# A change to a kernel

A Trainium2 kernel in raw Bass. Each change is traced through the code before it is run; then its result is given, and at the end why.

## The inputs

The reference program's inputs, by name, type and shape:

~~~text
x: float32 [3125, 256]
src: int32 [53125]
dst: int32 [53125]
edge_type_200: int32 [53125]
edge_weight: float32 [53125]
L0_gnn_Ws: float32 [4, 256, 64]
L0_gnn_bs: float32 [4, 64]
L0_gnn_aw: float32 [4, 129]
L0_gnn_ab: float32 [4]
L0_ffn_gate_w: float32 [256, 16]
L0_ffn_gate_b: float32 [16]
L0_ffn_w1: float32 [16, 256, 512]
L0_ffn_w2: float32 [16, 256, 512]
L0_ffn_w3: float32 [16, 512, 256]
L1_gnn_rel_emb: float32 [200, 256]
L1_gnn_weight_neighbor: float32 [256, 256]
L1_gnn_a: float32 [768, 1]
L1_gnn_W3: float32 [768, 768]
L1_gnn_loop_weight: float32 [256, 256]
L1_gnn_evolve_loop_weight: float32 [256, 256]
L1_ffn_attention_mask: float32 [8, 1, 1, 256]
L1_ffn_wr: float32 [256, 1]
L1_ffn_br: float32 [1]
L1_ffn_w1: float32 [256, 1024]
L1_ffn_b1: float32 [1024]
L1_ffn_w2: float32 [1024, 256]
L1_ffn_b2: float32 [256]
~~~

## The kernel

This version passes the check below. Parts that the changes do not touch are left out, as marked.

~~~python
from contextlib import ExitStack
import numpy as np
import concourse.bass as bass
from concourse import mybir
F32 = mybir.dt.float32
I32 = mybir.dt.int32
BF16 = mybir.dt.bfloat16
ALU = mybir.AluOpType
ACT = mybir.ActivationFunctionType
AX = mybir.AxisListType
P = 128
DEPTH = 4
TPG = 4
TPUS = (1, 2)
class Chain:
    def __init__(self, eng, sem):
        self.eng, self.sem, self.n, self.i, self.per = eng, sem, 0, None, 0
    def value(self):
        return self.n if self.i is None else self.i * self.per + (self.n - self.start * self.per)
    def link(self, ins):
        ins.then_inc(self.sem, 1)
        self.n += 1
        self.eng.wait_ge(self.sem, self.value())
    def enter(self, i, per, start=0):
        self.i, self.per, self.at, self.start = i, per, self.n, start
    def leave(self, end):
        assert self.n - self.at == self.per, (self.n - self.at, self.per)
        self.n, self.i = self.at + self.per * (end - self.start), None
def build(nc, a, out):
    N, D = a["x"].shape
    E = a["src"].shape[0]
    NT = -(-N // P)
    LAST = N - (NT - 1) * P
    EP = next(p for p in range(P, 0, -1) if E % p == 0)
    EC = E // EP
    H, _, O = a["L0_gnn_Ws"].shape
    R = a["L1_gnn_rel_emb"].shape[0]
    NE, _, FH = a["L0_ffn_w1"].shape
    FF = a["L1_ffn_w1"].shape[1]
    KD = D // P
    MT = (2 * N + NE * (P - 1)) // P
    MT += -MT % DEPTH
    W0 = D + 2 * H
    A0 = D + H
    W1 = D + 2
    T1 = 3 * D + 2
    A1 = D + R
    CH = 5
    NCH = NT // CH
    SELECTED = max(1, N // 2) - 1
    assert NT % CH == 0 and D == 2 * P and H * O == D and R > P
    ctx = ExitStack()
    def dram(name, shape, dt):
        return nc.dram_tensor(name, shape, dt).ap()
    table0 = dram("table0", (NT * P, A0), F32)
# ... lines 56 to 62 stand in the diff
        return c.enter_context(nc.psum_tensor(name, shape, F32))
    phase_sems = []
    def sem(name):
        phase_sems.append(nc.alloc_semaphore(name=name))
        return phase_sems[-1]
    def end_phase():
        nc.clear_and_free_semaphores(list(phase_sems))
        phase_sems.clear()
        nc.all_engine_barrier()
    X = sb("X", [P, NT, D])
    wcol = sb("wcol", [P, 3 * KD])
    relT = sb("relT", [P, KD, R])
    wts = sb("wts", [P, 2, NT])
    slot_row = sb("slot_row", [P, 2, MT], I32)
    unit_tile = [sb(f"unit_tile{l}", [P, 512 // TPUS[l]], I32) for l in range(2)]
    ident = sb("ident", [P, P])
    ident_b = sb("ident_b", [P, P], BF16)
    own = [sb(f"own{l}", [P, NT, h, 3], BF16) for l, h in enumerate((H, 1))]
    own_f = [sb(f"own_f{l}", [P, 2, NT, h]) for l, h in enumerate((H, 1))]
    iota = sb("iota", [P, R])
    ones = sb("ones", [P, P])
    before = sb("before", [P, P])
    padrow = sb("padrow", [P, NT])
# ... lines 86 to 88 left out
    norm_of = sb("norm_of", [P, 4, NT])
    turn = {e: ctx.enter_context(nc.semaphore(f"turn_{e}")) for e in ("pool", "dve", "act", "sp", "pe")}
    def hold(eng, name):
        eng.sem_inc(turn[name], 1)
    def ring(G, depth):
        def pipeline(eng, ahead, behind, step, besides=()):
            for s in range(-ahead, depth):
                step(s, None)
            at = 1
            for turns, beside in besides:
                with eng.Fori(at, at + turns) as q:
                    for r in range(depth):
                        step(None, (q, r))
                        beside(q, r)
                at += turns
            with eng.Fori(at, G // depth - 1) as q:
# ... lines 105 to 129 left out
    def ready_table(act, func):
        nc.scalar.activation(cell[:, :], eps[:, :], func)
# ... lines 132 to 137 left out
    class Dense:
        def __init__(self, tag, c, width):
# ... lines 140 to 145 left out
            self.spread, self.std, self.normed, self.turned, self.copied, self.product, self.used = (
                sem(tag + "_" + n) for n in ("spread", "std", "normed", "turned", "copied", "product", "used"))
        LINKS = 7
        def variance(self, link, t0, n):
            v = nc.vector
            at = bass.ds(t0, n)
            mean, gap, var = (norm_of[:, j, at] for j in range(3))
            even_mean, even_var, odd_mean, odd_var = (sixes[:, at, j] for j in (1, 2, 4, 5))
            link(v.tensor_tensor(mean, even_mean, odd_mean, ALU.add))
            link(v.tensor_scalar(mean, mean, 0.5, None, ALU.mult))
            link(v.tensor_tensor(gap, even_mean, odd_mean, ALU.subtract))
            link(v.tensor_tensor(gap, gap, gap, ALU.mult))
            link(v.tensor_tensor(var, even_var, odd_var, ALU.add))
            v.scalar_tensor_tensor(var, gap, D / 4.0, var, ALU.mult, ALU.add).then_inc(self.spread, 1)
        def inverse(self, dve, link, i, t0, n):
            at = bass.ds(t0, n)
            dve.wait_ge(self.std, i + 1)
            hold(dve, "dve")
            link(nc.vector.reciprocal(norm_of[:, 3, at], norm_of[:, 2, at]))
        def moments(self, dve, link, i, t0, n):
            self.variance(link, t0, n)
            self.inverse(dve, link, i, t0, n)
        def shift(self, t0, n):
            at = bass.ds(t0, n)
            return nc.vector.scalar_tensor_tensor(norm_of[:, 1, at], norm_of[:, 0, at], -1.0, norm_of[:, 3, at],
                                                  ALU.mult, ALU.mult)
        def scalar_std(self, act, i, t0, n):
# ... lines 173 to 175 left out
            nc.scalar.activation(var, var, ACT.Sqrt, bias=eps[:, :], scale=1.0 / D).then_inc(self.std, 1)
        def normalised(self, dst, t):
            return nc.vector.tensor_scalar(dst, X[:, bass.ds(t, 1), :].rearrange("p a d -> p (a d)"),
                                           norm_of[:, 0, bass.ds(t, 1)], norm_of[:, 3, bass.ds(t, 1)],
                                           ALU.subtract, ALU.mult)
        def norm(self, dve, at):
# ... lines 182 to 185 left out
            self.normalised(self.xn[:, r, :], t).then_inc(self.normed, 1)
        def scaled(self, act, at):
# ... lines 188 to 191 left out
            nc.scalar.activation(self.xn[:, r, :], X[:, bass.ds(t, 1), :].rearrange("p a d -> p (a d)"), ACT.Identity,
                                 bias=norm_of[:, 1, bass.ds(t, 1)], scale=norm_of[:, 3, bass.ds(t, 1)])\
                .then_inc(self.normed, 1)
        def transposes(self, pe, at):
            t, q, r = at
            pe.wait_ge(self.normed, t + 1)
            bank(pe, self.copied, at)
            for j in range(KD):
                ins = pe.transpose(self.psT[:, r % 2, j * P:(j + 1) * P], self.xn[:, r, j * P:(j + 1) * P],
                                   ident[:, :])
            ins.then_inc(self.turned, 1)
        def copy(self, act, at):
            t, q, r = at
            act.wait_ge(self.turned, t + 1)
            self.back(act, self.product, t, CH)
            nc.scalar.activation(self.xT[:, r, :, :],
                                 self.psT[:, r % 2, 0:D].rearrange("p (a b) -> p a b", a=KD),
                                 ACT.Copy).then_inc(self.copied, 1)
        def products(self, pe, at, weight):
            t, q, r = at
            pe.wait_ge(self.copied, t + 1)
            bank(pe, self.used, at)
            for j in range(KD):
                ins = pe.matmul(self.psF[:, r % 2, 0:self.width], self.xT[:, r, j, :],
                                weight[:, j, 0:self.width], start=(j == 0), stop=(j == KD - 1))
            ins.then_inc(self.product, 1)
# ... lines 218 to 228 left out
        def run_dve(self, dve, use):
            def step(s, dyn):
                soon, now = (self.locate(s, dyn, d) for d in (2, 0))
                if soon is not None:
                    self.norm(dve, soon)
                if now is not None:
                    dve.wait_ge(self.product, now[0] + 1)
                    use(now)
            self.pipeline(dve, 2, 0, step)
    class Sort:
        def __init__(self, tag, c, rows, cols, buckets, unit, units, oh=None, run=None, psum=None):
# ... lines 240 to 247 left out
            self.totals, self.sums = sem(tag + "_totals"), sem(tag + "_sums")
        def tensor(self, pe):
            pe.wait_ge(self.totals, 1)
# ... lines 251 to 253 left out
        def vector(self, dve, link, bucket, tile_of_unit, where, parts, placed):
            B, rows, cols, v = self.B, self.rows, self.cols, nc.vector
            oh, run, s, si = self.oh, self.run, self.small, self.smalli
            full = [rows, B, cols]
# ... lines 258 to 293 left out
    CB = 25
    NBLK = EC // CB
    NB = NT + 1
    CK = 8
    PIECE = 4096
    COLS = 4 * CK
    ROWS = -(-(EP * CB + NT * 2 * (CK - 1)) // COLS)
    SROWS = ROWS + -ROWS % 16
    KC = COLS // CK
# ... lines 303 to 307 left out
    ST = [g * TPG for g in GROUPS]
    UNITS_L = [s // u for s, u in zip(ST, TPUS)]
    FIELDS = (2, 2)
# ... lines 311 to 317 left out
    unumber = sb("unumber", [P, 4])
# ... lines 319 to 333 left out
    class EdgeSort:
# ... lines 335 to 342 left out
            self.base = sb(tag + "base", [EP, NBLK, NB], c=c)
            self.pos = sb(tag + "pos", [EP, 3, EC], I32, c=c)
            self.chunk = sb(tag + "chunk", [P, NBLK, KC], I32, c=c)
            self.small = sb(tag + "small", [P, 6, NB], c=c)
# ... lines 347 to 351 left out
            self.totals, self.counted = sem(tag + "totals"), sem(tag + "counted")
# ... lines 353 to 355 left out
                sem(tag + n) for n in ("addressed", "unit_ready", "unit_turned", "unit_kept"))
# ... lines 357 to 359 left out
                sem(tag + n) for n in ("marked", "put", "kept", "landed", "merged", "turned"))
# ... lines 361 to 396 left out
        def views(self, work):
# ... lines 398 to 401 left out
            else:
                spare = [work[:, j * nn:(j + 1) * nn] for j in range(6)]
                keep = [self.kept_numbers[:, j * nn:(j + 1) * nn] for j in range(4)]
# ... lines 405 to 413 left out
        def starts(self, link, work, total, earlier):
# ... lines 415 to 418 left out
            ahead = by_bucket(flat[7])
# ... lines 420 to 438 left out
            base = self.base[:, :, :]
            level = base.rearrange("p k b -> p (k b)")
# ... lines 441 to 454 left out
        def chunks(self, link, work):
# ... lines 456 to 458 left out
            moved = by_bucket(flat[6])
# ... lines 460 to 465 left out
            full = [P, NBLK, KC, NB]
# ... lines 467 to 472 left out
        def unit_starts(self, link, work):
            v, s = nc.vector, self.small
            nu = 4 // self.tpu
            few = [P, nu, NT]
# ... lines 477 to 481 left out
        def select(self, link, k, n, chosen, hot=None):
            v = nc.vector
            at, blocks = slice(k * CB, (k + n) * CB), slice(k, k + n)
            full = [EP, n, NB, CB]
# ... lines 486 to 510 left out
        def mark(self, dve, link, k, rows, cols, moved):
# ... lines 512 to 516 left out
            full = [EP, CB, ROWS]
# ... lines 518 to 523 left out
            full = [EP, CB, COLS]
# ... lines 525 to 557 left out
        def keep(self, act, k, psum, ordered):
            act.wait_ge(self.put, k + 1)
            nc.scalar.activation(ordered[0:ROWS, k, :, :],
                                 psum[0:ROWS, 0:self.nf * COLS].rearrange("p (f c) -> p c f", f=self.nf),
                                 ACT.Copy).then_inc(self.kept, 1)
# ... lines 563 to 593 left out
        def turn(self, pe, lines, banks):
            self.whole(pe)
            pe.wait_ge(self.kept, NBLK)
            for f in range(self.nf):
                for g in range(TILES // P):
                    ins = pe.transpose(banks[f][:, g * P:(g + 1) * P],
                                       lines[:, g, :].rearrange("p (e f) -> p e f", f=self.nf)[:, :, f], ident[:, :])
                ins.then_inc(self.turned, 1)
# ... lines 602 to 659 left out
        rows = work[0:EP, 0:2 * CB * ROWS].rearrange("p (k c r) -> p k c r", k=2, c=CB)
        moved = work[0:EP, 2 * CB * ROWS:].rearrange("p (k c f j) -> p k c f j", k=2, c=CB, f=FIELDS[0])
# ... lines 662 to 674 left out
        chain = sem("chain1")
        dn = Dense("ln0", c, W0)
# ... lines 677 to 681 left out
        wloaded, wready, fready, fstored = sem("wloaded"), sem("wready"), sem("fready"), [sem(f"fst{r}") for r in range(CH)]
# ... lines 683 to 816 left out
            def _(act):
                act.wait_ge(consts, 16)
                ready_table(act, ACT.Sqrt)
                act.wait_ge(blank_set, 2)
                for k in range(NBLK):
                    es.keep(act, k, psS[:, 2, :], ordered)
                dn.run_act(act)
            @block.tensor
            def _(pe):
                pe.wait_ge(consts, 16)
                pe.wait_ge(es.totals, 1)
                es.count(pe, psS[:, 0, :], psS[:, 1, :])
                for k in range(NBLK):
                    es.place(pe, k, rows, moved, psS[:, 2, :])
                    if k == 3:
                        es.turn_units(pe, psS[:, 0, :])
                pe.wait_ge(wready, 2)
                dn.run_pe(pe, wcat)
                es.turn(pe, lines, banks)
# ... lines 836 to 840 left out
        rows = sb(tag + "rows", [P, DEPTH, TPG, width + (R // 2 if l else 0)], c=c)
# ... lines 842 to 853 left out
        S = {n: sem(tag + n) for n in names}
# ... lines 855 to 862 left out
        chain = sem(tag + "chain")
# ... lines 864 to 1031 left out
    with ExitStack() as c2:
# ... lines 1033 to 1073 left out
                v.tensor_scalar(s, s, -1.0 / 20.0, 0.0, ALU.mult, ALU.min).then_inc(S["score"], 1)
# ... lines 1075 to 1159 left out
        with ExitStack() as c:
# ... lines 1161 to 1216 left out
                def _(pool):
                    nc.gpsimd.memset(zero[:, 0, :], 0.0).then_inc(zset, 1)
                    nc.gpsimd.iota(srt.unumber[:, :], [[1, MT]], base=0, channel_multiplier=0,
                                   allow_small_or_imprecise_dtypes=True).then_inc(zset, 1)
                    nc.gpsimd.iota(spare_row[:, :], [[P, MT]], base=(2 * NT + 1) * P, channel_multiplier=1,
                                   allow_small_or_imprecise_dtypes=True).then_inc(zset, 1)
# ... lines 1223 to 1369 left out
            with ExitStack() as cc:
# ... lines 1371 to 1419 left out
                with nc.Block() as block:
                    @block.sync
                    def _(sp):
                        def step(s, dyn):
                            t, q, r = locate(s, dyn, 0)
                            back(sp, S["h2"], t, WD)
                            hold(sp, "sp")
                            e = sp.value_load(texp[0:1, bass.ds(t, 1)], min_val=0, max_val=NE - 1)
                            for w, d in ((w1s, a["L0_ffn_w1"]), (w2s, a["L0_ffn_w2"]), (w3s, a["L0_ffn_w3"])):
                                if w is w3s:
                                    back(sp, S["y"], t, WD)
                                sp.dma_start(w[r], d[bass.ds(e, 1), :, :]
                                             .rearrange("e (j p) n -> p (e j) n", p=P)).then_inc(wland[r], 16)
                        pipeline(sp, 0, 0, step)
                        es1.load(sp, (lines1,))
                        es1.store_rows(sp, rowb1)
                    @block.gpsimd
                    def _(pool):
                        for s in range(1 - DEPTH, MT + 2):
# ... lines 1439 to 1448 left out
                            if s >= 2:
                                t = s - 2
                                pool.wait_ge(S["y_copied"], t + 1)
                                pool.indirect_dma_start(
                                    out=chosen_d,
                                    out_offset=bass.IndirectOffsetOnAxis(ap=slot_row[:, 1, t:t + 1], axis=0),
# ... lines 1455 to 1561 left out
    with ExitStack() as c4:
# ... lines 1563 to 1565 left out
        with ExitStack() as c:
            wl = sb("wl", [P, KD, 2 * D], c=c)
            with ExitStack() as cc:
# ... lines 1569 to 1580 left out
                wloaded, wready, chain = sem("w4_loaded"), sem("w4_ready"), sem("chain4")
                rel_p, high_ready, mid_ready = (sem("f4_" + n) for n in ("rel_product", "high", "mid"))
                fready, fstored = sem("f4_ready"), [sem(f"f4st{r}") for r in range(CH)]
                moved = sem("norm_moved")
                LEAD = CH + 3
                with nc.Block() as block:
# ... lines 1587 to 1608 left out
                    def _(pool):
                        for i in range(NCH):
                            pool.wait_ge(token_land[i], 32)
                            pool.sem_inc(token_have, 1)
                    @block.vector
                    def _(dve):
                        v = nc.vector
                        ch = Chain(dve, chain)
# ... lines 1617 to 1634 left out
                        def mix(t, j):
                            xt, row = (m[:, t, :] for m in (X, token_rows[j]))
# ... lines 1637 to 1718 left out
                    def _(pe):
                        pe.wait_ge(wloaded, 16)
# ... lines 1721 to 1740 left out
            inverse = sb("inverse", [P, 2, TPG], c=c)
# ... lines 1742 to 1746 left out
            def l1_counts(act, at, rows, oh, S):
                g, q, r = at
                counts = rows[:, r, :, :].bitcast(BF16)
                act.wait_ge(S["counted"], g)
                hold(act, "act")
                for t in range(TPG):
                    ins = nc.scalar.activation(away[:, t, :], iota_b[:, :], ACT.Abs, scale=-1.0,
                                               bias=etype1[:, bass.ds(g * TPG + t, 1)])
# ... lines 1755 to 1757 left out
                nc.scalar.activation(counts[:, :, T1:T1 + R], away[:, :, :], ACT.Relu, scale=-1.0, bias=ones[:, 0:1])\
                    .then_inc(S["counted"], 1)
            def l1_own(dve, v, at, rows, psA, sc, S, fetched):
                g, q, r = at
                dve.wait_ge(S["own_e"], g + 1)
                v.tensor_reduce(mine[:, r % 2, :], psA[:, r % 2, 0:TPG * 3].rearrange("p (t j) -> p t j", t=TPG),
                                AX.X, ALU.add).then_inc(S["own_used"], 1)
            def l1_pair(dve, v, at, rows, psA, sc, S, fetched):
# ... lines 1766 to 1769 left out
                v.tensor_tensor(s, rows[:, r, :, 0:1], mine[:, r % 2, :].unsqueeze(2), ALU.add).then_inc(own_summed, 1)
# ... lines 1771 to 1775 left out
            def l1_shift(dve, v, at, rows, psA, sc, S, fetched):
# ... lines 1777 to 1779 left out
                v.tensor_tensor(s, s, s, ALU.subtract).then_inc(S["score"], 1)
            def l1_exp(act, at, rows, psA, sc, S):
                g, q, r = at
                act.wait_ge(S["score"], g + 1)
                nc.scalar.activation(sc[:, r % 2, :, :], sc[:, r % 2, :, :], ACT.Exp).then_inc(S["weight"], 1)
            def l1_inverse(dve, v, at, rows, psA, sc, oh, S):
# ... lines 1786 to 1789 left out
                v.reciprocal(inverse[:, r % 2, :], sc[:, r % 2, :, 0]).then_inc(tail, 1)
# ... lines 1791 to 1804 left out
            def l1_act_beside(q, r):
# ... lines 1806 to 1811 left out
                if r == 2:
                    act.wait_ge(looped, q)
                    hold(act, "act")
                    act.activation(tile, psL[:, :], ACT.Copy).then_inc(loop_kept, 1)
# ... lines 1816 to 1824 left out
            def l1_sync(sp, S):
                sp.wait_ge(S["acc_zero"], 2)
                sp.sem_inc(loop_kept, 1)
            def l1_product(pe, out, oh, rows, r, t, start, stop):
                lhs, row = oh[:, r, t, :], rows[:, r, t, :].bitcast(BF16)
# ... lines 1830 to 1836 left out
        with ExitStack() as c:
# ... lines 1838 to 1843 left out
            chain, updated = sem("chain5"), sem("updated")
# ... lines 1845 to 1847 left out
            with nc.Block() as block:
                @block.vector
                def _(dve):
                    v = nc.vector
                    link = Chain(dve, chain).link
                    def update(s, dyn):
# ... lines 1854 to 1856 left out
                        xt, agg, excess, evolved = (m.rearrange("p a w -> p (a w)") for m in (
# ... lines 1858 to 1860 left out
                        v.scalar_tensor_tensor(xt, excess, deg[:, 1, at], evolved, ALU.mult, ALU.add).then_inc(looped, 1)
# ... lines 1862 to 1869 left out
                        v.scalar_tensor_tensor(xt, upd[:, r, :], 0.0, xt, ALU.max, ALU.add).then_inc(updated, 1)
# ... lines 1871 to 1874 left out
                def _(act):
                    def step(s, dyn):
                        soon, nxt = (locate(s, dyn, d) for d in (2, 1))
                        if nxt is not None:
# ... lines 1879 to 1881 left out
                            nc.scalar.activation(cntT[:, r, 0, :], psC[:, r % 2, 0:P], ACT.Copy)
                            nc.scalar.activation(cntT[0:R - P, r, 1, :], psC[0:R - P, r % 2, P:2 * P], ACT.Copy)\
                                .then_inc(ccopied, 1)
                            act.wait_ge(cready, t + 1)
                            hold(act, "act")
                            nc.scalar.activation(deg[:, 1, bass.ds(t, 1)], deg[:, 0, bass.ds(t, 1)], ACT.Sign)\
                                .then_inc(received, 1)
                        if soon is not None:
                            t, q, r = soon
                            back(act, cturned, t, CH)
                            hold(act, "act")
                            nc.scalar.activation(cnt[:, r, :],
                                                 acc1[:, bass.ds(t, 1), D:A1].rearrange("p a w -> p (a w)"),
                                                 ACT.Copy, accum_out=deg[:, 0, bass.ds(t, 1)]).then_inc(cready, 1)
                    pipeline(act, 2, 0, step)
                @block.tensor
                def _(pe):
                    def step(s, dyn):
                        nxt, now = (locate(s, dyn, d) for d in (1, 0))
                        if nxt is not None:
                            t, q, r = nxt
                            pe.wait_ge(cready, t + 1)
                            bank(pe, ccopied, nxt)
                            pe.transpose(psC[:, r % 2, 0:P], cnt[:, r, 0:P], ident[:, :])
                            pe.transpose(psC[0:R - P, r % 2, P:2 * P], cnt[:, r, P:R], ident[:, :])\
                                .then_inc(cturned, 1)
                        if now is not None:
                            t, q, r = now
                            pe.wait_ge(ccopied, t + 1)
                            bank(pe, added, now)
                            pe.matmul(psG[:, r % 2, 0:D], cntT[:, r, 0, :], relW[:, 0, :], start=True, stop=False)
                            pe.matmul(psG[:, r % 2, 0:D], cntT[0:R - P, r, 1, :], relW[0:R - P, 1, :], start=False,
                                      stop=True).then_inc(gsum, 1)
                    pipeline(pe, 1, 0, step)
# ... lines 1916 to 2097 stand in the diff
        "L1_gnn_weight_neighbor", "L1_gnn_a", "L1_gnn_W3", "L1_gnn_loop_weight", "L1_gnn_evolve_loop_weight",
        "L1_ffn_attention_mask", "L1_ffn_wr", "L1_ffn_br", "L1_ffn_w1", "L1_ffn_b1", "L1_ffn_w2", "L1_ffn_b2"]
def kernel(**inputs):
    import numpy as _np
    import concourse.bacc as _bacc
    from concourse import mybir as _mybir
    from concourse.bass_utils import run_bass_kernel_spmd as _run
    nc = _bacc.Bacc("TRN2", target_bir_lowering=False, num_devices=1)
    arrays, args = {}, {}
    for name in _INS:
        v = _np.ascontiguousarray(inputs[name])
        arrays[f"in_{name}_dram"] = v
# ... lines 2110 to 2114 left out
~~~

## The check

Each version is built for the chip and then run in the instruction-level simulator with its race detector on. The run must end, and the outputs must be finite and agree with the reference within bounds. A version can fail by a data race, a semaphore race, a deadlock, NaN or inf, wrong values, a read of memory that it has not written, or a refusal by the build. The simulator fills memory that was never written with NaN and refuses most reads of bytes that still belong to an earlier tile.

## Change 1, to the kernel above

~~~diff
--- before.py
+++ after.py
@@ -56,7 +56,6 @@
     table1 = dram("table1", (NT * P, T1 // 2), F32)
     token_d = dram("token_rows", ((NT + 1) * P, D), F32)
     chosen_d = dram("chosen_rows", ((2 * NT + 1 + MT) * P, D), F32)
-    score_d = dram("score_d", (NT * P, 1), F32)
     def sb(name, shape, dt=F32, c=ctx):
         return c.enter_context(nc.sbuf_tensor(name, shape, dt))
     def ps(name, shape, c):
@@ -1916,182 +1915,287 @@
             end_phase()
     with ExitStack() as c:
         dn = Dense("ln4", c, 1)
-        Z = sb("Z", [P, NT, D], c=c)
-        zT = sb("zT", [P, KD, NT * P], c=c)
-        wrc = sb("wrc", [P, KD, 1], c=c)
+        FT = -(-SELECTED // P)
+        BITS, DIGITS = 4, 32 // 4
+        WAYS = 1 << BITS
+        chunks = [range(lo, min(lo + n, FT)) for lo, n in zip(*(lambda s: (np.cumsum([0] + s[:-1]).tolist(), s))(
+            [FT % CH] * (FT % CH > 0) + [CH] * (FT // CH)))]
+        NH = 2 * FF // P
+        HALF = CH * P // 2
+        assert FT * P <= N and D + 1 <= 512 and WAYS + 1 <= R and chunks[-1][-1] == FT - 1
+        rows_z = dram("normed_rows", (NT * P, D + 1), F32)
+        Z = sb("Z", [P, NT, D + 1], c=c)
+        wrb = sb("wr_row", [P, D], c=c)
         brc = sb("brc", [P, 1], c=c)
         w1 = sb("f_w1", [P, KD, FF], c=c)
         w2 = sb("f_w2", [P, FF // P, D], c=c)
         b1 = sb("f_b1", [P, FF // P], c=c)
         b2 = sb("f_b2", [P, D], c=c)
-        score = sb("score", [P, NT], c=c)
-        srow = sb("srow", [P, NT * P], c=c)
-        above = sb("above", [P, NT * P], mybir.dt.bfloat16, c=c)
-        tie = sb("tie", [P, P], c=c)
-        earlier = sb("earlier", [P, P], c=c)
-        rank = sb("rank", [P, 3, NT], c=c)
-        HALF = CH * P // 2
-        hid = sb("f_hid", [P, FF // P, 2 * HALF], c=c)
+        weighed = sb("weighed", [P, D], c=c)
+        score = sb("score", [P, 2, NT], c=c)
+        nib = sb("nib", [P, 1 + DIGITS, NT], I32, c=c)
+        digit = sb("digit", [P, 2 + DIGITS, NT], c=c)
+        turnedover = sb("turned_over", [P, DIGITS, NT], c=c)
+        reach = sb("reach", [P, WAYS - 1, NT], c=c)
+        level = sb("level", [P, 3, WAYS - 1], c=c)
+        few = sb("few", [P, 3], c=c)
+        mask = sb("mask", [P, 4, NT], c=c)
+        place = sb("place", [P, 6, NT], c=c)
+        totals = sb("totals", [P, 2 * NT], c=c)
+        placei = sb("placei", [P, 3, NT], I32, c=c)
+        from_sel = sb("from_selected", [P, NT], c=c)
+        low_hot = sb("slot_low", [P, NT, P], BF16, c=c)
+        tile_hot = sb("slot_tile", [P, NT, 2, FT], BF16, c=c)
+        row_of = sb("row_of_slot", [P, FT], I32, c=c)
+        held = sb("row_part", [P, FT], c=c)
+        real = sb("real_slot", [P, FT], c=c)
+        G = sb("G", [P, FT, D + 1], c=c)
+        share = sb("share", [P, FT], c=c)
+        zT = sb("zT", [P, KD, FT * P], c=c)
+        hid = sb("f_hid", [P, 2, FF // P, 2 * HALF], c=c)
+        YF = sb("YF", [P, FT, D], c=c)
         psHid = ps("f_psH", [P, 2, 512], c)
         psY = ps("f_psY", [P, 2, 512], c)
-        xland, wloaded, chain, rowland, kept_rows = (sem(n) for n in ("w6_xl", "w6_loaded", "chain6", "rowland", "kept_rows6"))
-        stored_s, zTc = sem("stored_s"), sem("zTc")
-        hidp, gelu, yp, yd, hfree = sem("hidp"), sem("gelu"), sem("yp"), sem("yd"), sem("hfree")
-        final, outd, chunk_free = sem("final"), sem("outd"), sem("chunk_free")
-        residual, biased = sem("residual"), sem("biased")
-        NH = 2 * FF // P
-        assert NH + CH >= NT - CH
-        YF = sb("YF", [P, NT, D], c=c)
+        psT, psCount, psSlot = dn.psT, dn.psF[:, 0, :], dn.psF[:, 1, :]
+        wloaded, xland, chain = sem("w6_loaded"), sem("w6_xl"), sem("chain6")
+        moved, zready, scored, stored = sem("z_moved"), sem("z_ready"), sem("z_scored"), sem("z_stored")
+        counted, totalled = sem("digit_counted"), sem("digit_totalled")
+        marked, prefixed = sem("rows_marked"), sem("rows_prefixed")
+        slotted, inverted, addressed = sem("slots_marked"), sem("slots_inverted"), sem("slots_addressed")
+        numbered = sem("numbered")
+        landed = [sem(f"rows_landed6_{i}") for i in range(len(chunks))]
+        turned, zTc, hidp, gelu = sem("f_turned"), sem("f_zT"), sem("f_hidden"), sem("f_gelu")
+        yp, based, ydone, shared = sem("f_y"), sem("f_based"), sem("f_ydone"), sem("f_shared")
+        residual, outd, scattered = sem("residual"), sem("outd"), sem("out_added")
         with nc.Block() as block:
             @block.sync
             def _(sp):
-                with nc.allow_non_contiguous_dma(reason="one small vector, row j * 128 + p to partition p"):
-                    sp.dma_start(wrc[:, :, :], a["L1_ffn_wr"].rearrange("(j p) o -> p j o", p=P)).then_inc(wloaded, 16)
+                sp.dma_start(wrb[:, :], a["L1_ffn_wr"].rearrange("d o -> (d o)").partition_broadcast(P)).then_inc(wloaded, 16)
                 sp.dma_start(brc[:, :], a["L1_ffn_br"].partition_broadcast(P)).then_inc(wloaded, 16)
                 sp.dma_start(w1[:, :, :], a["L1_ffn_w1"].rearrange("(j p) n -> p j n", p=P)).then_inc(xland, 16)
                 sp.dma_start(w2[:, :, :], a["L1_ffn_w2"].rearrange("(j p) n -> p j n", p=P)).then_inc(xland, 16)
                 with nc.allow_non_contiguous_dma(reason="one small vector, hidden unit j * 128 + p to partition p"):
                     sp.dma_start(b1[:, :], a["L1_ffn_b1"].rearrange("(j p) -> p j", p=P)).then_inc(xland, 16)
                 sp.dma_start(b2[:, :], a["L1_ffn_b2"].partition_broadcast(P)).then_inc(xland, 16)
-                sp.wait_ge(dn.used, NT)
-                with nc.allow_non_contiguous_dma(reason="the scores, turned once"):
-                    sp.dma_start(score_d.rearrange("(t p) o -> p (t o)", p=P), score[:, :]).then_inc(stored_s, 16)
-                sp.wait_ge(stored_s, 16)
-                sp.dma_start(srow[:, :], score_d.rearrange("n o -> (n o)").partition_broadcast(P)).then_inc(rowland, 16)
-                with sp.Fori(0, NCH - 1) as i:
-                    sp.wait_ge(final, i + 1)
-                    sp.dma_start(out[bass.ds(i * (CH * P), CH * P), :].rearrange("(t p) d -> p t d", p=P),
-                                 X[:, bass.ds(i * CH, CH), :]).then_inc(outd, 16)
-                sp.wait_ge(final, NCH)
-                t0 = (NCH - 1) * CH
-                sp.dma_start(out[t0 * P:(NT - 1) * P, :].rearrange("(t p) d -> p t d", p=P), X[:, t0:NT - 1, :])\
-                    .then_inc(outd, 16)
+                sp.wait_ge(zready, NT)
+                sp.wait_ge(scored, 2)
+                for i in range(NCH):
+                    at = slice(i * CH, (i + 1) * CH)
+                    sp.dma_start(rows_z[i * CH * P:(i + 1) * CH * P, :].rearrange("(t p) d -> p t d", p=P), Z[:, at, :])\
+                        .then_inc(stored, 16)
+                for i in range(NCH):
+                    sp.wait_ge(residual, i + 1)
+                    t0, t1 = i * CH, min((i + 1) * CH, NT - 1)
+                    sp.dma_start(out[t0 * P:t1 * P, :].rearrange("(t p) d -> p t d", p=P), X[:, t0:t1, :])\
+                        .then_inc(outd, 16)
                 sp.dma_start(out[(NT - 1) * P:N, :], X[0:LAST, NT - 1, :]).then_inc(outd, 16)
                 sp.wait_ge(outd, 16 * (NCH + 1))
+            @block.gpsimd
+            def _(pool):
+                g = nc.gpsimd
+                g.iota(from_sel[:, :], [[P, NT]], base=SELECTED, channel_multiplier=1,
+                       allow_small_or_imprecise_dtypes=True).then_inc(numbered, 1)
+                g.memset(real[:, :], 1.0).then_inc(numbered, 1)
+                pool.wait_ge(numbered, 2)
+                g.affine_select(out=real[:, FT - 1:FT], in_=real[:, FT - 1:FT], compare_op=ALU.is_gt, fill=0.0,
+                                base=SELECTED - (FT - 1) * P, pattern=[[0, 1]], channel_multiplier=-1)\
+                    .then_inc(numbered, 1)
+                pool.wait_ge(stored, 16 * NCH)
+                pool.wait_ge(addressed, 1)
+                for i, tiles in enumerate(chunks):
+                    for k in tiles:
+                        pool.indirect_dma_start(out=G[:, k, :], out_offset=None, in_=rows_z,
+                                                in_offset=bass.IndirectOffsetOnAxis(ap=row_of[:, k:k + 1], axis=0))\
+                            .then_inc(landed[i], 16)
+                for i in range(NCH):
+                    at = slice(i * CH, (i + 1) * CH)
+                    g.tensor_tensor(X[:, at, :], X[:, at, :], Z[:, at, 0:D], ALU.add).then_inc(residual, 1)
+                pool.wait_ge(outd, 16 * (NCH + 1))
+                for k in range(FT):
+                    pool.wait_ge(ydone, k + 1)
+                    pool.indirect_dma_start(out=out, out_offset=bass.IndirectOffsetOnAxis(ap=row_of[:, k:k + 1], axis=0),
+                                            in_=YF[:, k, :], in_offset=None, compute_op=ALU.add).then_inc(scattered, 16)
+                pool.wait_ge(scattered, 16 * FT)
             @block.vector
             def _(dve):
                 v = nc.vector
-                ch = Chain(dve, chain)
-                link = ch.link
+                link = Chain(dve, chain).link
+                dn.variance(link, 0, NT)
+                dn.inverse(dve, link, 0, 0, NT)
+                dn.shift(0, NT).then_inc(moved, 1)
+                alive, greater, ahead, tied = (mask[:, j, :] for j in range(4))
+                need, way, passed = (few[:, j:j + 1] for j in range(3))
+                link(v.tensor_scalar(alive, padrow[:, :], -1.0, 1.0, ALU.mult, ALU.add))
+                link(v.memset(greater, 0.0))
+                link(v.memset(need, float(SELECTED)))
                 dve.wait_ge(wloaded, 32)
-                dn.moments(dve, link, 0, 0, NT)
-                def scores(at):
-                    t, q, r = at
-                    v.tensor_tensor(score[:, bass.ds(t, 1)], dn.psF[:, r % 2, 0:1], brc[:, :], ALU.add)\
-                        .then_inc(dn.used, 1)
-                    dn.normalised(Z[:, bass.ds(t, 1), :].rearrange("p a d -> p (a d)"), t).then_inc(kept_rows, 1)
-                dn.run_dve(dve, scores)
-                dve.wait_ge(kept_rows, NT)
-                dve.wait_ge(rowland, 16)
-                link(v.memset(rank[:, :, :], 0.0))
-                link(v.tensor_tensor(earlier[:, :], ones[:, :], before[:, :], ALU.subtract))
-                link(v.tensor_tensor(earlier[:, :], earlier[:, :], ident[:, :], ALU.subtract))
                 for t in range(NT):
-                    own = score[:, t:t + 1]
-                    if t:
-                        v.tensor_scalar(above[:, 0:t * P], srow[:, 0:t * P], own, 0.0, ALU.is_ge, ALU.add,
-                                        accum_out=rank[:, 0, t:t + 1])
-                    v.tensor_scalar(above[:, t * P:N], srow[:, t * P:N], own, 0.0, ALU.is_gt, ALU.add,
-                                    accum_out=rank[:, 1, t:t + 1])
-                    n = min(P, N - t * P)
-                    link(v.scalar_tensor_tensor(tie[:, 0:n], srow[:, t * P:t * P + n], own, earlier[:, 0:n],
-                                                ALU.is_equal, ALU.mult, accum_out=rank[:, 2, t:t + 1]))
-                for j in range(1, 3):
-                    link(v.tensor_tensor(rank[:, 0, :], rank[:, 0, :], rank[:, j, :], ALU.add))
-                link(v.scalar_tensor_tensor(rank[:, 1, :], rank[:, 0, :], float(SELECTED), score[:, :], ALU.is_lt,
-                                            ALU.mult))
-                dve.wait_ge(residual, 1)
-                with dve.Fori(0, NCH) as i:
-                    dve.wait_ge(biased, i + 1)
-                    for k in range(CH):
-                        t = bass.ds(i * CH + k, 1)
-                        xt, y = (m[:, t, :].rearrange("p a d -> p (a d)") for m in (X, YF))
-                        ins = v.scalar_tensor_tensor(xt, y, rank[:, 1, t], xt, ALU.mult, ALU.add)
-                    ins.then_inc(final, 1)
+                    dve.wait_ge(zready, t + 1)
+                    link(v.scalar_tensor_tensor(weighed[:, :], Z[:, t, 0:D], 1.0, wrb[:, :], ALU.mult, ALU.mult,
+                                                accum_out=score[:, 0, t:t + 1]))
+                v.tensor_tensor(score[:, 1, :], score[:, 0, :], brc[:, :].to_broadcast([P, NT]), ALU.add).then_inc(scored, 1)
+                dve.wait_ge(scored, 1)
+                v.tensor_copy(Z[:, :, D], score[:, 1, :]).then_inc(scored, 1)
+                bits = score[:, 1, :].bitcast(I32)
+                v.tensor_scalar(nib[:, DIGITS, :], bits, 31, 1, ALU.arith_shift_right, ALU.bitwise_and)
+                for d in range(DIGITS):
+                    ins = v.tensor_scalar(nib[:, d, :], bits, 32 - BITS * (d + 1), WAYS - 1, ALU.arith_shift_right,
+                                          ALU.bitwise_and)
+                link(ins)
+                link(v.tensor_copy(digit[:, 0:DIGITS + 1, :], nib[:, :, :]))
+                digits, below = digit[:, 0:DIGITS, :], digit[:, DIGITS, :]
+                link(v.tensor_scalar(turnedover[:, :, :], digits, -2.0, float(WAYS - 1), ALU.mult, ALU.add))
+                link(v.tensor_tensor(turnedover[:, :, :], turnedover[:, :, :],
+                                     below.unsqueeze(1).to_broadcast([P, DIGITS, NT]), ALU.mult))
+                link(v.tensor_tensor(digits, digits, turnedover[:, :, :], ALU.add))
+                link(v.tensor_scalar(digit[:, DIGITS + 1, :], below, -WAYS / 2.0, WAYS / 2.0, ALU.mult, ALU.add))
+                link(v.tensor_tensor(digit[:, 0, :], digit[:, 0, :], digit[:, DIGITS + 1, :], ALU.add))
+                full = [P, WAYS - 1, NT]
+                for d in range(DIGITS):
+                    here = digit[:, d, :]
+                    link(v.scalar_tensor_tensor(place[:, 0, :], here, 1.0, alive, ALU.add, ALU.mult))
+                    link(v.tensor_tensor(reach[:, :, :], place[:, 0, :].unsqueeze(1).to_broadcast(full),
+                                         iota[:, 2:WAYS + 1].unsqueeze(2).to_broadcast(full), ALU.is_ge))
+                    v.tensor_reduce(level[:, 0, :], reach[:, :, :], AX.X, ALU.add).then_inc(counted, 1)
+                    if d:
+                        link(v.tensor_tensor(greater, greater, ahead, ALU.add))
+                    dve.wait_ge(totalled, d + 1)
+                    total = psCount[:, 0:WAYS - 1]
+                    link(v.tensor_scalar(level[:, 1, :], total, need, 0.0, ALU.is_ge, ALU.add, accum_out=way))
+                    link(v.scalar_tensor_tensor(level[:, 2, :], iota[:, 0:WAYS - 1], way, total, ALU.is_equal, ALU.mult,
+                                                accum_out=passed))
+                    link(v.tensor_tensor(need, need, passed, ALU.subtract))
+                    link(v.scalar_tensor_tensor(ahead, here, way, alive, ALU.is_gt, ALU.mult))
+                    ins = v.scalar_tensor_tensor(alive, here, way, alive, ALU.is_equal, ALU.mult)
+                    if d < DIGITS - 1:
+                        link(ins)
+                    else:
+                        ins.then_inc(marked, 1)
+                link(v.tensor_tensor(greater, greater, ahead, ALU.add))
+                def numbers(i, into):
+                    dve.wait_ge(prefixed, i + 1)
+                    link(v.tensor_copy(totals[:, :], psSlot[:, 0:2 * NT]))
+                    inside, whole = totals[:, 0:NT], totals[:, NT:2 * NT]
+                    link(v.tensor_tensor_scan(place[:, 1, :], whole, whole, 0.0, ALU.add, ALU.max))
+                    link(v.tensor_tensor(place[:, 1, :], place[:, 1, :], whole, ALU.subtract))
+                    link(v.tensor_tensor(into, place[:, 1, :], inside, ALU.add))
+                numbers(0, place[:, 2, :])
+                dve.wait_ge(marked, 1)
+                link(v.scalar_tensor_tensor(tied, place[:, 2, :], need, alive, ALU.is_lt, ALU.mult))
+                v.tensor_tensor(tied, tied, greater, ALU.add).then_inc(marked, 1)
+                dve.wait_ge(numbered, 3)
+                numbers(1, place[:, 2, :])
+                dve.wait_ge(marked, 2)
+                link(v.tensor_tensor(place[:, 3, :], from_sel[:, :], place[:, 2, :], ALU.subtract))
+                link(v.tensor_tensor(place[:, 4, :], place[:, 2, :], place[:, 3, :], ALU.subtract))
+                link(v.tensor_tensor(place[:, 4, :], place[:, 4, :], tied, ALU.mult))
+                link(v.tensor_tensor(placei[:, 0, :], place[:, 4, :], place[:, 3, :], ALU.add))
+                v.tensor_scalar(placei[:, 1, :], placei[:, 0, :], P - 1, None, ALU.bitwise_and)
+                link(v.tensor_scalar(placei[:, 2, :], placei[:, 0, :], P.bit_length() - 1, None, ALU.arith_shift_right))
+                tiles = [P, NT, FT]
+                link(v.tensor_tensor(tile_hot[:, :, 1, :], placei[:, 2, :].unsqueeze(2).to_broadcast(tiles),
+                                     iota[:, 0:FT].unsqueeze(1).to_broadcast(tiles), ALU.is_equal))
+                link(v.tensor_tensor(tile_hot[:, :, 0, :], tile_hot[:, :, 1, :],
+                                     iota[:, 0:NT].unsqueeze(2).to_broadcast(tiles), ALU.mult))
+                link(v.tensor_scalar(tile_hot[:, :, 1, :], tile_hot[:, :, 1, :], unumber[:, 0:1], None, ALU.mult))
+                for i in range(NCH):
+                    at = slice(i * CH, (i + 1) * CH)
+                    v.tensor_tensor(low_hot[:, at, :], placei[:, 1, at].unsqueeze(2).to_broadcast([P, CH, P]),
+                                    iota[:, 0:P].unsqueeze(1).to_broadcast([P, CH, P]), ALU.is_equal).then_inc(slotted, 1)
+                dve.wait_ge(inverted, 1)
+                link(v.tensor_copy(held[:, :], psCount[:, FT:2 * FT]))
+                v.scalar_tensor_tensor(row_of[:, :], psCount[:, 0:FT], float(P), held[:, :], ALU.mult, ALU.add)\
+                    .then_inc(addressed, 1)
+                dve.wait_ge(xland, 64)
+                for i, tiles in enumerate(chunks):
+                    dve.wait_ge(landed[i], 16 * len(tiles))
+                    at = slice(tiles[0], tiles[-1] + 1)
+                    v.tensor_tensor(share[:, at], G[:, at, D], real[:, at], ALU.mult).then_inc(shared, 1)
+                    for k in tiles:
+                        dve.wait_ge(yp, k + 1)
+                        v.tensor_tensor(YF[:, k, :], psY[:, k % 2, 0:D], b2[:, :], ALU.add).then_inc(based, 1)
+                        dve.wait_ge(based, k + 1)
+                        dve.wait_ge(shared, i + 1)
+                        v.tensor_scalar(YF[:, k, :], YF[:, k, :], share[:, k:k + 1], None, ALU.mult).then_inc(ydone, 1)
             @block.scalar
             def _(act):
+                ready_table(act, ACT.Sqrt)
                 dn.scalar_std(act, 0, 0, NT)
-                def keep(t):
-                    at = t, t // CH, t % CH
-                    dn.copy(act, at)
-                    act.wait_ge(dn.copied, t + 1)
-                    nc.scalar.activation(zT[:, :, t * P:(t + 1) * P], dn.xT[:, at[2], :, :], ACT.Copy)\
-                        .then_inc(zTc, 1)
-                def chunk(i, beside=lambda n: None):
+                act.wait_ge(moved, 1)
+                for t in range(NT):
+                    nc.scalar.activation(Z[:, t, 0:D], X[:, t, :], ACT.Identity, bias=norm_of[:, 1, t:t + 1],
+                                         scale=norm_of[:, 3, t:t + 1]).then_inc(zready, 1)
+                ready_table(act, ACT.Gelu_apprx_tanh)
+                def keep(k):
+                    act.wait_ge(turned, k + 1)
+                    nc.scalar.activation(zT[:, :, k * P:(k + 1) * P],
+                                         psT[:, k % 2, 0:D].rearrange("p (a b) -> p a b", a=KD), ACT.Copy).then_inc(zTc, 1)
+                for k in chunks[0]:
+                    keep(k)
+                act.wait_ge(xland, 64)
+                for i, tiles in enumerate(chunks):
+                    half = len(tiles) * P // 2
+                    after = list(chunks[i + 1]) if i + 1 < len(chunks) else []
                     for n in range(NH):
                         m, h = n // 2, n % 2
-                        beside(n)
                         act.wait_ge(hidp, i * NH + n + 1)
-                        if n == 0:
-                            act.wait_ge(hfree, i + 1)
-                        nc.scalar.activation(hid[:, m, h * HALF:(h + 1) * HALF], psHid[:, h, 0:HALF],
+                        if n == 0 and i >= 2:
+                            act.wait_ge(yp, chunks[i - 2][-1] + 1)
+                        nc.scalar.activation(hid[:, i % 2, m, h * half:(h + 1) * half], psHid[:, h, 0:half],
                                              ACT.Gelu_apprx_tanh, bias=b1[:, m:m + 1]).then_inc(gelu, 1)
-                    for k in range(CH):
-                        beside(NH + k)
-                        act.wait_ge(yp, i * CH + k + 1)
-                        hold(act, "act")
-                        nc.scalar.activation(YF[:, bass.ds(i * CH + k, 1), :].rearrange("p a d -> p (a d)"),
-                                             psY[:, k % 2, 0:D], ACT.Copy).then_inc(yd, 1)
-                for t in range(CH):
-                    keep(t)
-                act.wait_ge(xland, 64)
-                chunk(0, lambda n: keep(CH + n) if CH + n < NT else None)
-                with act.Fori(1, NCH) as i:
-                    chunk(i)
+                        if n % 3 == 2 and n // 3 < len(after):
+                            keep(after[n // 3])
             @block.tensor
             def _(pe):
-                pe.wait_ge(wloaded, 32)
-                def score_tile(t):
-                    if t + 1 < NT:
-                        dn.transposes(pe, (t + 1, (t + 1) // CH, (t + 1) % CH))
-                    dn.products(pe, (t, t // CH, t % CH), wrc)
-                def chunk(i, beside=lambda n: None):
+                for d in range(DIGITS):
+                    pe.wait_ge(counted, d + 1)
+                    pe.matmul(psCount[:, 0:WAYS - 1], ones[:, :], level[:, 0, :], start=True, stop=True)\
+                        .then_inc(totalled, 1)
+                for i, rows in enumerate((mask[:, 0, :], mask[:, 3, :])):
+                    pe.wait_ge(marked, i + 1)
+                    pe.matmul(psSlot[:, 0:NT], before[:, :], rows, start=True, stop=True)
+                    pe.matmul(psSlot[:, NT:2 * NT], ones[:, :], rows, start=True, stop=True).then_inc(prefixed, 1)
+                for t in range(NT):
+                    pe.wait_ge(slotted, t // CH + 1)
+                    ins = pe.matmul(psCount[:, 0:2 * FT], low_hot[:, t, :],
+                                    tile_hot[:, t, :, :].rearrange("p k m -> p (k m)"), start=(t == 0), stop=(t == NT - 1))
+                ins.then_inc(inverted, 1)
+                def turn(k):
+                    if k >= 2:
+                        pe.wait_ge(zTc, k - 1)
+                    for j in range(KD):
+                        ins = pe.transpose(psT[:, k % 2, j * P:(j + 1) * P], G[:, k, j * P:(j + 1) * P], ident[:, :])
+                    ins.then_inc(turned, 1)
+                pe.wait_ge(landed[0], 16 * len(chunks[0]))
+                for k in chunks[0]:
+                    turn(k)
+                pe.wait_ge(xland, 64)
+                for i, tiles in enumerate(chunks):
+                    half = len(tiles) * P // 2
+                    after = list(chunks[i + 1]) if i + 1 < len(chunks) else []
+                    pe.wait_ge(zTc, tiles[-1] + 1)
                     for n in range(NH):
                         m, h = n // 2, n % 2
-                        if n < 2:
-                            pe.wait_ge(chunk_free, i + 1)
-                        else:
+                        if i * NH + n >= 2:
                             pe.wait_ge(gelu, i * NH + n - 1)
+                        at = tiles[0] * P + h * half
                         for j in range(KD):
-                            ins = pe.matmul(psHid[:, h, 0:HALF], w1[:, j, m * P:(m + 1) * P],
-                                            zT[:, j, bass.ds(i * (2 * HALF) + h * HALF, HALF)],
+                            ins = pe.matmul(psHid[:, h, 0:half], w1[:, j, m * P:(m + 1) * P], zT[:, j, at:at + half],
                                             start=(j == 0), stop=(j == KD - 1))
                         ins.then_inc(hidp, 1)
-                        beside(n)
+                        if n % 3 == 1 and n // 3 < len(after):
+                            if n == 1:
+                                pe.wait_ge(landed[i + 1], 16 * len(after))
+                            turn(after[n // 3])
                     pe.wait_ge(gelu, i * NH + NH)
-                    pe.sem_inc(chunk_free, 1)
-                    for k in range(CH):
+                    for k in tiles:
                         if k >= 2:
-                            pe.wait_ge(yd, i * CH + k - 1)
+                            pe.wait_ge(based, k - 1)
+                        at = (k - tiles[0]) * P
                         for m in range(FF // P):
-                            ins = pe.matmul(psY[:, k % 2, 0:D], hid[:, m, k * P:(k + 1) * P],
-                                            w2[:, m, :], start=(m == 0), stop=(m == FF // P - 1))
+                            ins = pe.matmul(psY[:, k % 2, 0:D], hid[:, i % 2, m, at:at + P], w2[:, m, :],
+                                            start=(m == 0), stop=(m == FF // P - 1))
                         ins.then_inc(yp, 1)
-                        beside(NH + k)
-                    pe.wait_ge(yd, i * CH + CH)
-                    pe.sem_inc(hfree, 1)
-                dn.transposes(pe, (0, 0, 0))
-                for t in range(CH):
-                    score_tile(t)
-                pe.wait_ge(zTc, CH)
-                pe.wait_ge(xland, 64)
-                pe.sem_inc(hfree, 1)
-                chunk(0, lambda n: score_tile(CH + n) if CH + n < NT else None)
-                pe.wait_ge(zTc, NT)
-                with pe.Fori(1, NCH) as i:
-                    chunk(i)
-            @block.gpsimd
-            def _(pool):
-                pool.sem_inc(chunk_free, 1)
-                pool.wait_ge(kept_rows, NT)
-                nc.gpsimd.tensor_tensor(X[:, :, :], X[:, :, :], Z[:, :, :], ALU.add).then_inc(residual, 1)
-                pool.wait_ge(xland, 64)
-                with pool.Fori(0, NCH) as i:
-                    pool.wait_ge(yd, i * CH + CH)
-                    hold(pool, "pool")
-                    y = YF[:, bass.ds(i * CH, CH), :]
-                    nc.gpsimd.tensor_tensor(y, y, b2[:, :].unsqueeze(1).to_broadcast([P, CH, D]), ALU.add)\
-                        .then_inc(biased, 1)
     ctx.close()
 _INS = ["x", "src", "dst", "edge_type_200", "edge_weight", "L0_gnn_Ws", "L0_gnn_bs", "L0_gnn_aw", "L0_gnn_ab",
         "L0_ffn_gate_w", "L0_ffn_gate_b", "L0_ffn_w1", "L0_ffn_w2", "L0_ffn_w3", "L1_gnn_rel_emb",
~~~

### Trace

1. Hunks in order.
   - Hunk one drops DRAM `score_d`.
   - Hunk two, allocations: adds DRAM `rows_z`. `Z` grows to D+1 columns. Adds `nib`, `digit`, `mask`, `place`, `low_hot`, `tile_hot`, `row_of`, `G`, `share`, and a doubled `hid`. `zT` and `YF` shrink to FT tiles. `psCount` and `psSlot` are named on the two planes of `dn.psF`.
   - SP stores `Z`, then `X`.
   - Pool gathers, adds the residual and scatter-adds to `out`.
   - DVE does scores, a radix select and slot numbers.
   - ACT normalises, evacuates and applies Gelu.
   - PE counts, prefixes, inverts, transposes and runs the FFN.

2. Is `score_d` still used? Its printed uses are all in removed SP lines. Left-out lines cannot be judged.

3. Normalisation. `dn.inverse` waits on `std`, which `scalar_std` raises. `dn.shift(0, NT).then_inc(moved, 1)` follows the linked reciprocal, and ACT waits on `moved` before using `norm_of` 1 and 3. ACT writes x*r - mean*r into `Z[:, t, 0:D]`, and DVE waits `zready >= t + 1`. The two `ready_table` writes of `cell` are separated by `std`, `moved` and the wait. Closed.

4. Scores. `weighed` is linked on every trip, so its rewrites are ordered. The bias add raises `scored` to 1, DVE waits on that, and the copy to `Z[:, :, D]` raises it to 2. SP waits for `scored` 2 and `zready` NT before storing. Can different increments meet either wait? Both increments are DVE's, in its order, and the second follows the first wait. `brc` and `wrb` are covered by `wloaded >= 32`, two DMAs.

5. Digits. Shifts run 28, 24, ..., 0 with mask 15, and 31 with mask 1 gives the sign. The Trainium skill, in its page on DVE scalar operands and raw-bit mode, says logical ops pass raw bits in bit-vector mode. For a negative score, digit becomes 15 - digit. The top digit adds 8 for a positive score and 0 for a negative one: positive nibbles 0..7 become 8..15, negative 8..15 become 7..0. Order is right. The nine unlinked writes are disjoint and the last is linked, on a FIFO engine.

6. Count loop, d = 0. `place[:, 0, :]` is 1..16 for live rows and 0 for dead ones. `iota[:, 2:17]` has 15 thresholds, so `level` 0 counts digits >= 1..15. PE waits `counted` 1 and writes `psCount`; DVE waits `totalled` 1. `way` is the number of thresholds whose total reaches `need`. `passed` is total[way], or 0 when way is 15. Then `need` drops, and `ahead` and `alive` are formed. At d = 1 the PE write needs `counted` 2, raised after the linked reads of `total`. At d = 7 `alive` raises `marked`. `greater` gains `ahead` of d = 0..6 inside the loop and of d = 7 after it. Each operation has at most one PSUM tensor input.

7. Prefix numbers. The removed `earlier` was ones - before - ident, which fixes `before[k, m]` as 1 for k < m. As lhsT it gives an exclusive prefix over partitions. Two `start=True` matmuls share the `psSlot` bank: does the second spoil the first? The PSUM page of the Trainium skill says the flag clears bits, not data, and neither group accumulates further. The scan gives max(s + w, w) with w >= 0, a running sum; minus `whole` it is exclusive. The second pair waits `marked` 2, raised after the linked copy of `psSlot`.

8. Slots. Selected rows get their number; others get SELECTED + index - number. This is a permutation. Padding rows have `alive` 0 and the highest indices, so their slots are at least N, and the assert `FT * P <= N` keeps them out. `tile_hot` holds t and the partition, both exact in bf16 up to 256. `unumber[:, 0:1]` must hold p; its fill is in left-out lines. The inverse matmul has 2*FT columns; `row_of` = t*128 + p, matching the `(t p)` layout of `rows_z`. PE overwrites `psCount` only after `slotted` 1, past the last count read.

9. Pool. Gathers wait `stored >= 16 * NCH` and `addressed`. Each chunk's `landed[i]` is awaited only at its full total, so mixed completions do no harm. The residual add rewrites `X`; ACT's reads of `X` ended at `zready` NT, which SP awaited before the stores that pool awaits. SP stores X chunk i after `residual` i + 1. The last tile is split at LAST rows.

10. Scatter-add. Do repeated destinations or concurrent accumulates collide? The DMA page warns that a duplicate index in one DMA, or another access of the same bytes, loses an addition. Slots name distinct rows in and across tiles, and pool waits `outd >= 16 * (NCH + 1)` first. Spare slots in the last tile name real unselected rows, with `real` 0: base SELECTED - (FT-1)*128 - p > 0 keeps exactly the selected ones. They add a finite zero.

11. FFN pipeline. `psHid`: at n, PE waits `gelu` i*NH + n - 1, the evacuation of n - 2. `hid[:, i % 2]`: ACT waits `yp` of chunk i - 2. `psY`: PE waits `based` k - 1. `psT`: `turn` waits `zTc` k - 1. Each frees the same bank before reuse. The multiply of `YF` waits `based` and `shared`.

12. Are all tiles of the next chunk turned? PE turns at n = 1, 4, 7, 10, 13 and ACT keeps at n = 2, 5, 8, 11, 14. Five tiles need NH >= 15, that is FF >= 1024. With a smaller FF and at least two chunks, `pe.wait_ge(zTc, tiles[-1] + 1)` would never be met. The printed code takes FF from `a["L1_ffn_w1"].shape[1]`, and the inputs give that shape as [256, 1024], so FF is 1024 and NH is 16. The removed assert `NH + CH >= NT - CH` only bounds NH from below by NT. For NH = 16 the schedule runs: turn(after[0]) precedes keep at n = 2, and turn(after[2]) at n = 7 needs the keep from n = 2. No cycle.

13. Chunk list: a remainder chunk comes first, then fives; the cumulative starts match, and the last index is FT - 1. Space: `hid` doubles, while `srow`, `above`, `tie`, half of `zT` and half of `YF` go, against `G` and `low_hot` added. The net growth looks modest, but no total can be formed. PSUM keeps `psHid`, `psY` and the Dense banks.

14. Numerics: the summation order of the scores changes. A flip at the cut needs two scores within rounding, which is unlikely.

15. Weighing: no certain fault was found. The open doubts are the SBUF total and the left-out fill of `unumber`. The riskiest new access is the accumulating scatter into `out`, closed by `pool.wait_ge(outd, 16 * (NCH + 1))` and the slot permutation. The forecast is a pass.

Verdict before the run: it passes the check (chance of passing: 75 in 100).

### Result

The version passed the check. It also gave the right result on a Trainium2 chip.

## Why change 1 passed

A near version failed with a data race:

~~~text
RaceCondition: Single-core race (core 0)
WRITE(weighed) without proper synchronization with prior op WRITE(weighed) which is DVE instruction #4141, but this WRITE is only synchronized with DVE instructions through #4140.
Prior Instruction I-14986 : DVE TensorScalarPtr wait:S[z_ready]>=1 out=[dt.float32@weighed_set:[[256, 128], [1, 256]], dt.float32@score_set:[[50, 128], [1, 1]]] in=[dt.float32@Z_set:[[6425, 128], [1, 256]], 1, dt.float32@wr_row_set:[[256, 128], [1, 256]]] op0=AluOpType.mult reverse0=False op1=AluOpType.mult reverse1=False apply_transpose=False is_tensor_scalar_addr=False is_scalar_tensor_tensor=True is_tensor_tensor_scan=False negate_second_output=False 
[cut]
~~~

From that version to this one:

~~~diff
--- before.py
+++ after.py
@@ -2032,7 +2032,6 @@
                 for t in range(NT):
                     dve.wait_ge(zready, t + 1)
-                    ins = v.scalar_tensor_tensor(weighed[:, :], Z[:, t, 0:D], 1.0, wrb[:, :], ALU.mult, ALU.mult,
-                                                 accum_out=score[:, 0, t:t + 1])
-                link(ins)
+                    link(v.scalar_tensor_tensor(weighed[:, :], Z[:, t, 0:D], 1.0, wrb[:, :], ALU.mult, ALU.mult,
+                                                accum_out=score[:, 0, t:t + 1]))
                 v.tensor_tensor(score[:, 1, :], score[:, 0, :], brc[:, :].to_broadcast([P, NT]), ALU.add).then_inc(scored, 1)
                 dve.wait_ge(scored, 1)
~~~

The place nearest to breaking is the scratch buffer `weighed`. Each of the NT score instructions rewrites all of `weighed[:, :]`, and of its two outputs only `score[:, 0, t:t + 1]` moves between trips. Here `link(v.scalar_tensor_tensor(weighed[:, :], ...` increments the chain and waits for it before the next trip, so each rewrite follows a completed one.

The near version kept `ins` and linked only the last trip. Its message names that pair: WRITE(weighed) against prior WRITE(weighed), DVE instruction #4141, with the later write synchronized only through #4140. The prior instruction waits on `z_ready` >= 1, so it is the first trip. `dve.wait_ge(zready, t + 1)` orders DVE behind ACT and says nothing of DVE's own earlier write. The rule comes from the message: issue order on DVE does not order two writes of the same bytes. The DVE page likewise says that its DRAIN does not make a same-engine read-after-write safe. Nothing printed here reads `weighed`; what the near version does on a chip is not run.

The other large risk, the accumulating scatter, is kept by `pool.wait_ge(outd, 16 * (NCH + 1))` and by slots that name distinct rows. This version passed the simulator and gave the right result on a chip.

The trace in hindsight. The forecast was right. Step 4 decided it, with "`weighed` is linked on every trip".

Step 5 miscounts: "The nine unlinked writes are disjoint and the last is linked". There are nine writes of `nib`, one sign and eight digits; eight are unlinked and the ninth is linked. The conclusion stands.

Step 12's condition on FF is also met by arithmetic. The message's `Z` stride is 6425 = 25 * 257, so NT is 25, and the removed assert `NH + CH >= NT - CH` gave NH >= 15. NH is even, hence at least 16 and FF at least 1024. The trace did not have that stride.

The pass settles the SBUF total and the fill of `unumber`, which steps 13 and 8 left to unseen lines. Step 14 rested on a guess about close scores; the outputs agreed.

To carry over. When a raw Bass loop on DVE gains an accumulating instruction with a throwaway full-size output, check that every trip's write to that scratch is ordered behind the previous one, not only the last, even if nothing reads it.
